# A change to a kernel

A Trainium2 kernel in raw Bass. Each change is traced through the code before it is run; then its result is given, and at the end why.

## The inputs

The reference program's inputs, by name, type and shape:

~~~text
L0_attn_x: float32 [16, 256, 128]
L0_attn_Wq: float32 [128, 1024]
L0_attn_Wkv: float32 [128, 2048]
L0_attn_Wo: float32 [1024, 128]
L0_attn_bo: float32 [128]
L0_ffn_router_W: float32 [128, 15]
L0_ffn_router_b: float32 [15]
L0_ffn_sW1: float32 [128, 128]
L0_ffn_sb1: float32 [128]
L0_ffn_sW2: float32 [128, 128]
L0_ffn_sb2: float32 [128]
L0_ffn_eW1: float32 [15, 128, 128]
L0_ffn_eb1: float32 [15, 128]
L0_ffn_eW2: float32 [15, 128, 128]
L0_ffn_eb2: float32 [15, 128]
L0_c: float32 [16, 128]
L0_wmod: float32 [128, 768]
L1_attn_w_qs: float32 [128, 1024]
L1_attn_w_ks: float32 [128, 1024]
L1_attn_w_vs: float32 [128, 1024]
L1_attn_w_rel_pos_k: float32 [192, 1024]
L1_attn_rel_embed_bias: float32 [1, 8, 1, 128]
L1_attn_rel_pos_bias: float32 [1, 8, 1, 128]
L1_attn_w_out: float32 [1024, 128]
L1_attn_b_out: float32 [128]
L1_ffn_w12: float32 [8, 512, 128]
L1_ffn_w3: float32 [8, 128, 256]
L1_ffn_gate_w: float32 [8, 128]
L1_c: float32 [16, 128]
L1_wmod: float32 [128, 768]
L2_attn_Wqkv: float32 [128, 384]
L2_attn_Wproj: float32 [128, 128]
L2_ffn_gate_w1: float32 [128, 128]
L2_ffn_gate_b1: float32 [128]
L2_ffn_gate_w2: float32 [8, 128]
L2_ffn_gate_b2: float32 [8]
L2_ffn_W1: float32 [512, 128]
L2_ffn_b1: float32 [512]
L2_ffn_W2: float32 [128, 512]
L2_ffn_b2: float32 [128]
L2_ffn_TW1: float32 [8, 512, 128]
L2_ffn_Tb1: float32 [8, 512]
L2_ffn_TW2: float32 [8, 128, 512]
L2_ffn_Tb2: float32 [8, 128]
L2_c: float32 [16, 128]
L2_wmod: float32 [128, 768]
L3_attn_W_q: float32 [128, 128]
L3_attn_W_k: float32 [128, 128]
L3_attn_W_v: float32 [128, 128]
L3_attn_W_o: float32 [128, 128]
L3_ffn_router_w: float32 [128, 8]
L3_ffn_w_gate: float32 [8, 128, 64]
L3_ffn_w_up: float32 [8, 128, 64]
L3_ffn_w_down: float32 [8, 64, 128]
L3_ffn_ws_gate: float32 [128, 128]
L3_ffn_ws_up: float32 [128, 128]
L3_ffn_ws_down: float32 [128, 128]
L3_c: float32 [16, 128]
L3_wmod: float32 [128, 768]
~~~

## The kernel

This version passes the check below. Parts that the changes do not touch are left out, as marked.

~~~python
import math
from contextlib import ExitStack
import numpy as np
import concourse.bass as bass
from concourse import mybir
F32 = mybir.dt.float32
BF16 = mybir.dt.bfloat16
F32R = mybir.dt.float32r
ALU = mybir.AluOpType
ACT = mybir.ActivationFunctionType
AX_X = mybir.AxisListType.X
NB = 16
# ... lines 13 to 23 left out
        self.item = base + s // per
        self.count = base * per + s
        self.p = s % per
    def shift(self, by):
        return Step(self.base, self.s + by, self.per)
# ... lines 29 to 31 left out
    def ring(self, n):
        return self.s % n
# ... lines 34 to 41 left out
def wait(eng, sem, step, each=1, extra=0, item=False):
    if not step.real:
        return
    n = (step.item if item else step.count) * each + each - extra
    eng.wait_ge(sem, n)
# ... lines 47 to 51 left out
def signals(nc, ctx, prefix, names):
    sems = {x: nc.alloc_semaphore(f"{prefix}{x}") for x in names}
    def give_back():
        nc.clear_and_free_semaphores(list(sems.values()))
# ... lines 56 to 78 left out
def cut_hT(act, n, at, ready, rounded):
    wait(act, ready, at, item=True)
    r = at.s // at.per % 2
    act.copy(n.hT2[:, r, 0, :], n.hT[:, r, :]).then_inc(rounded, 1)
def cut_hT_rest(pool, n, at, rounded, rest_ready):
    wait(pool, rounded, at, item=True)
# ... lines 85 to 111 left out
def add_residual(dve, n, at, y, gate, bias, chain, per_item, parts, chain0=2):
# ... lines 113 to 129 left out
def residual_by_pool(pool, n, at, y, gate, y_ready, each, weighted, added, item=False):
    wait(pool, added, at.shift(-at.per), item=True)
    wait(pool, y_ready, at, each, item=item)
    g = gate[:, at.item, :].unsqueeze(1).to_broadcast([P, NT, P])
    pool.tensor_tensor(n.delta[:], y, g, ALU.mult).then_inc(weighted, 1)
    wait(pool, weighted, at, item=True)
    pool.tensor_tensor(n.x[:, at.item, :, :], n.x[:, at.item, :, :], n.delta[:], ALU.add).then_inc(added, 1)
def row_stats(dve, n, at, added):
    wait(dve, added, at, item=True)
# ... lines 139 to 141 left out
def prologue(nc, d, k, first):
    with ExitStack() as ctx:
# ... lines 144 to 154 left out
        with nc.Block() as block:
            @block.sync
            def _(sp):
# ... lines 158 to 164 left out
                load_weights(sp, nc, k, d, first)
# ... lines 166 to 168 left out
                load_gate(sp, k, first)
# ... lines 170 to 228 left out
def load_weight_piece(sp, k, d, phase, piece):
    at = 0
    for name, shape, parts in WEIGHTS[phase]:
        size, cuts = int(np.prod(shape)), PIECES.get(name, 1)
        if 0 <= piece < cuts:
            part = size // cuts
            whole = d[name]
            if cuts > 1:
                whole = whole[:, piece * part:(piece + 1) * part]
            sp.dma_start(k.arena[phase % 2][0:parts, at + piece * part:at + (piece + 1) * part], whole
# ... lines 239 to 243 left out
    at, views = 0, {}
# ... lines 245 to 279 left out
def attention0(nc, d, k):
    phase, PER = 0, 8
# ... lines 282 to 285 left out
    with ExitStack() as ctx:
# ... lines 287 to 300 left out
        o_ps, y_ps = k.banks[6], k.banks[7]
        names = ("chain", "var", "std", "rstd", "xn", "ht_mm", "ht", "ht_rounded", "ht_cut", "A_mm", "A_rounded", "A_cut",
                 "xA_mm", "xA_rounded", "xA", "v", "s_mm",
                 "nmax", "masked", "exp", "den", "rec", "p", "pT_mm", "pT0", "pT1", "o_mm", "oT", "y_mm", "res")
        s = signals(nc, ctx, "a0_", names)
        LAST, LEAD, LAG = PER - 1, 6, 4
        def halves(x, i, first, end):
            return [x[:, i, part, first:end] for part in range(2)]
        with nc.Block() as block:
# ... lines 310 to 320 left out
            def _(act):
# ... lines 322 to 326 left out
                def step(at):
                    nx, b1, b2, b3 = at.shift(1), at.shift(-1), at.shift(-2), at.shift(-3)
                    def exps(h):
# ... lines 330 to 333 left out
                        act.activation(p[:, at.ring(4), h, 0:P], s_ps[h][:, 0:P], ACT.Exp,
                                       bias=nmax[:, r, h, 0:1], accum_out=sums[:, r, h, 0:1])
                        act.activation(p[:, at.ring(4), h, P:C], s_ps[h][:, T:2 * T], ACT.Exp,
                                       bias=nmax[:, r, h, 1:2], accum_out=sums[:, r, h, 1:2]).then_inc(s["exp"], 1)
                    if b3.real:
                        wait(act, s["o_mm"], b3)
                        wait(act, s["y_mm"], b3.shift(-2))
                        act.copy(oT[:, b3.ring(2), :], o_ps[:, 0:T]).then_inc(s["oT"], 1)
                    if b2.real:
                        wait(act, s["pT_mm"], b2, 2)
                        wait(act, s["o_mm"], b2.shift(-2))
                        act.copy(pT[:, b2.ring(2), 1, :], pT_ps[1][:, 0:C]).then_inc(s["pT1"], 1)
# ... lines 346 to 351 left out
                    if nx.real:
                        wait(act, s["s_mm"], nx.shift(-2), 2)
                        for h in range(2):
                            wait(act, s["xA_mm"], nx, 2, 1 - h)
                            act.copy(xA[:, 2 * nx.ring(2) + h, 0, :], xA_ps[h][:, 0:T]).then_inc(s["xA_rounded"], 1)
                        wait(act, s["o_mm"], nx.shift(-4))
                        act.copy(v[:, nx.ring(4)], xA_ps[1][:, T:2 * T].rearrange("p (t d) -> p t d", t=NT)).then_inc(s["v"], 1)
# ... lines 359 to 364 left out
            def _(pe):
# ... lines 366 to 372 left out
                def step(at):
                    nx, b1, b2, b3 = at.shift(1), at.shift(-1), at.shift(-2), at.shift(-3)
# ... lines 375 to 416 left out
                    if b2.real:
# ... lines 418 to 422 left out
                        for j in range(NT):
                            for h in range(2):
                                mm = pe.matmul(o_ps[64 * h:64 * h + 64, j * P:T],
# ... lines 426 to 428 left out
                        mm.then_inc(s["o_mm"], 1)
                    if b3.real:
                        wait(pe, s["oT"], b3)
                        before = b3.shift(-PER)
                        if b3.p == 0 and before.real:
                            pe.wait_ge(s["chain"], before.item * 3 + 3)
                        for t in range(NT):
                            mm = pe.matmul(y_ps[:, t * P:(t + 1) * P], oT[:, b3.ring(2), t * P:(t + 1) * P],
                                           w["wo0"][:, b3.p, :], start=(b3.p == 0 and t == 0),
                                           stop=(b3.p == LAST), skip_group_check=True)
# ... lines 439 to 441 left out
            def _(dve):
# ... lines 443 to 454 left out
                def step(at):
                    nx, b1, b2, b3 = at.shift(1), at.shift(-1), at.shift(-2), at.shift(-3)
                    ended = b3.real and b3.p == LAST
# ... lines 458 to 462 left out
                    if b2.real:
                        wait(dve, s["pT_mm"], b2, 2, 1)
                        wait(dve, s["o_mm"], b2.shift(-2))
# ... lines 466 to 495 left out
                    if ended:
                        wait(dve, s["y_mm"], b3)
                        residual(b3, "bias")
                    if ended:
                        residual(b3, "gate")
# ... lines 501 to 505 left out
def build(nc, d, out, phases, first=0):
    with ExitStack() as ctx:
        k = Shared()
        k.norms = Norms(nc, ctx)
        k.psum = ctx.enter_context(nc.psum_tensor("bank", [P, 8 * 512], F32))
# ... lines 511 to 524 left out
        prologue(nc, d, k, first)
# ... lines 526 to 537 left out
def softmax_top(dve, s, spare, at, E, K, r, b, acc_each=1, transposed=True):
# ... lines 539 to 556 left out
    before = at.shift(-at.per)
# ... lines 558 to 576 left out
def ffn0(nc, d, k):
    phase, PER, E, K = 1, 16, 15, 3
    n = k.norms
    w = weights(k, phase)
    with ExitStack() as ctx:
# ... lines 582 to 594 left out
        with nc.Block() as block:
# ... lines 596 to 609 left out
            def _(act):
                std_of_rows(act, n, s["var"], s["std"])
                act.wait_ge(k.weights_in[phase], 16 * weight_pieces(phase))
                for e in range(0, PER, 4):
                    act.copy(e1w[:, e:e + 4, 0, :], w["e1w"][:, e:e + 4, :]).then_inc(s["w_rounded"], 1)
                def step(at):
# ... lines 616 to 627 left out
                    if at.p == 9 and ni.real:
                        wait(act, s["nmax"], ni, item=True)
                        for t in range(NT):
                            i = act.activation(b["e"][:, t, :], b["logits"][:, t, :], ACT.Exp, bias=b["nmax"][:, t:t + 1],
                                               accum_out=b["sums"][:, t:t + 1])
                        i.then_inc(s["rexp"], 1)
                    if at.p == 13 and ni.real:
                        wait(act, s["cwT_mm"], ni, item=True)
                        wait(act, s["y_mm"], at.shift(-14))
                        act.copy(cwT[:, r, :], cwT_ps[0:16, 0:T]).then_inc(s["cwT"], 1)
                walk(act, PER, 2, 12, 2, step)
            @block.tensor
            def _(pe):
                pe.wait_ge(k.weights_in[phase], 16 * weight_pieces(phase))
                def step(at):
                    nx, ni = at.shift(1), at.shift(PER)
                    if nx.real:
# ... lines 645 to 649 left out
                        matmul3(pe, h_ps[nx.ring(2)][:, 0:T], [e1w[:, nx.p, part, :] for part in range(2)],
                                [n.hT2[:, nx.s // PER % 2, part, :] for part in range(2)]).then_inc(s["h_mm"], 1)
# ... lines 652 to 736 left out
def attention1(nc, d, k):
    phase, PER = 2, 8
# ... lines 739 to 743 left out
    with ExitStack() as ctx:
# ... lines 745 to 769 left out
        s_ps, pT_ps, o_ps, y_ps = k.banks[4:8]
        names = ("chain", "var", "std", "rstd", "xn", "ht_mm", "ht", "ht_rounded", "ht_cut", "bias_mm", "bias", "r_mm",
                 "r_row", "r_out", "r_in", "A_mm", "A_rounded", "A_cut", "WW_mm", "WW", "R_mm", "R_rounded", "R_cut",
                 "xA_mm", "xA_rounded", "xA", "v_mm", "v", "pos_mm", "pos", "s_mm", "sc", "nmax", "exp", "rec", "p",
                 "pT_mm", "pT", "o_mm", "oT", "y_mm", "res")
# ... lines 775 to 778 left out
        def halves(x, i, first, end):
            return [x[:, i, part, first:end] for part in range(2)]
        with nc.Block() as block:
# ... lines 782 to 809 left out
            def _(act):
                std_of_rows(act, n, s["var"], s["std"])
                def round_R(h):
                    act.wait_ge(s["R_mm"], h + 1)
                    act.copy(R[:, h, 0, :], k.banks[4 + h % 2][:]).then_inc(s["R_rounded"], 1)
# ... lines 815 to 826 left out
                def step(at):
                    n1, n2, b2, b3 = at.shift(1), at.shift(2), at.shift(-2), at.shift(-3)
                    if b3.real:
                        wait(act, s["o_mm"], b3)
                        wait(act, s["y_mm"], b3.shift(-2))
                        act.copy(oT[:, b3.ring(2), :], o_ps[:, 0:T]).then_inc(s["oT"], 1)
                    if b2.real:
                        wait(act, s["pT_mm"], b2)
                        wait(act, s["o_mm"], b2.shift(-2))
                        act.copy(pT[:, b2.ring(2)], pT_ps[:].rearrange("p (j q) -> p j q", j=NT)
# ... lines 837 to 842 left out
                    if n1.real:
                        wait(act, s["v_mm"], n1)
                        wait(act, s["o_mm"], n1.shift(-4))
                        act.copy(v[:, n1.ring(4)], v_ps[:, 0:T].rearrange("p (t d) -> p t d", t=NT)
# ... lines 847 to 853 left out
                    if at.real:
# ... lines 855 to 857 left out
                        for t in range(NT):
                            i = act.activation(p[:, at.ring(4), t, :], p[:, at.ring(4), t, :], ACT.Exp, bias=nmax[:, r, t:t + 1],
# ... lines 860 to 863 left out
            def _(pe):
# ... lines 865 to 903 left out
                def step(at):
                    n1, n2, b2, b3 = at.shift(1), at.shift(2), at.shift(-2), at.shift(-3)
# ... lines 906 to 943 left out
                    if b3.real:
                        wait(pe, s["oT"], b3)
                        before = b3.shift(-PER)
                        if b3.p == 0 and before.real:
                            pe.wait_ge(s["chain"], before.item * 3 + 3)
                        for t in range(NT):
                            mm = pe.matmul(y_ps[:, t * P:(t + 1) * P], oT[:, b3.ring(2), t * P:(t + 1) * P],
                                           w["wo1"][:, b3.p, :], start=(b3.p == 0 and t == 0), stop=(b3.p == LAST),
                                           skip_group_check=True)
                        mm.then_inc(s["y_mm"], 1)
                    if n2.real:
                        wait(pe, s["pos"], n2.shift(-1))
                        for t in range(NT):
                            first = P if t == 0 else 0
                            mm = matmul3(pe, pos_ps[t][:, 0:PITCH], halves(n.hT2, n2.s // PER % 2, t * P, (t + 1) * P),
                                         halves(R, n2.p, first, first + PITCH))
                        mm.then_inc(s["pos_mm"], 1)
                    if b2.real:
# ... lines 962 to 964 left out
                        for j in range(NT):
                            mm = pe.matmul(o_ps[:, 0:T], v[:, b2.ring(4), j, :], pT[:, b2.ring(2), j, :],
                                           start=(j == 0), stop=(j == 1))
                        mm.then_inc(s["o_mm"], 1)
                walk(pe, PER, 2, LEAD, LAG, step)
            @block.vector
            def _(dve):
# ... lines 972 to 996 left out
                def step(at):
                    n2, b1, b3 = at.shift(2), at.shift(-1), at.shift(-3)
                    ended = b3.real and b3.p == LAST
# ... lines 1000 to 1032 left out
                    if n2.real:
                        wait(dve, s["pos_mm"], n2)
                        wait_ring(dve, written, n2.shift(-2))
                        for t in range(NT):
                            first = P if t == 0 else 0
                            i = dve.tensor_tensor(pos[:, n2.ring(2), t, :], pos_ps[t][:, 0:PITCH],
                                                  r_rows[:, n2.p, first:first + PITCH], ALU.add)
                        i.then_inc(s["pos"], 1)
                    if ended:
                        wait(dve, s["y_mm"], b3)
                        residual(b3, "bias")
                    if ended:
                        residual(b3, "gate")
                walk(dve, PER, 2, LEAD, LAG, step)
def ffn1(nc, d, k):
    phase, PER, E = 3, 8, 8
# ... lines 1049 to 1051 left out
    with ExitStack() as ctx:
# ... lines 1053 to 1065 left out
        part = sb("part", [P, NT, E])
# ... lines 1067 to 1074 left out
        with nc.Block() as block:
# ... lines 1076 to 1090 left out
            def _(act):
                std_of_rows(act, n, s["var"], s["std"])
                act.wait_ge(k.weights_in[phase], 16 * weight_pieces(phase))
                for e in range(E):
                    act.copy(w12[:, e, 0, :], w["w12"][:, e, :]).then_inc(s["w_rounded"], 1)
# ... lines 1096 to 1111 left out
            def _(pe):
                pe.wait_ge(k.weights_in[phase], 16 * weight_pieces(phase))
                def step(at):
                    nx, ni = at.shift(1), at.shift(PER)
                    if nx.real:
# ... lines 1117 to 1120 left out
                        hT = [n.hT2[:, nx.s // PER % 2, part, :] for part in range(2)]
                        def cols(c):
                            return [w12[:, nx.p, part, c * P:(c + 1) * P] for part in range(2)]
# ... lines 1124 to 1156 left out
            def _(dve):
# ... lines 1158 to 1166 left out
                def step(at):
# ... lines 1168 to 1197 left out
                    if at.p == 5 and ni.real:
# ... lines 1199 to 1203 left out
                        for t in range(NT):
                            i = dve.tensor_scalar(part[:, t, :], is_top[:, 1, t, :], second[:, t:t + 1], None, ALU.mult)
                        i.then_inc(s["cw"], 1)
                        dve.wait_ge(s["cw"], 2 * ni.item + 1)
                        for t in range(NT):
                            i = dve.scalar_tensor_tensor(out=cw[:, (at.s // PER + 1) % 2, t, :], in0=is_top[:, 0, t, :],
                                                         scalar=tilt[:, t:t + 1], in1=part[:, t, :], op0=ALU.mult,
# ... lines 1211 to 1231 left out
def rope_attention(nc, d, k, phase):
    PER, H, DH, PARTS, G = 4, 16, 8, 3, 4
# ... lines 1234 to 1242 left out
    with ExitStack() as ctx:
# ... lines 1244 to 1258 left out
        shift = sb("shift", [P, 2, NT, SHIFTS, 2 * G], BF16)
# ... lines 1260 to 1264 left out
        s_ps, sT_ps, o_ps, misc_ps = k.psum[:, 0:6 * T], k.psum[:, 6 * T:12 * T], k.banks[6], k.banks[7]
        names = ("chain", "var", "std", "rstd", "xn", "ht_mm", "ht", "q_mm", "q_terms", "k_mm", "k_terms", "cut",
                 "written_q", "written_k", "v_mm", "v", "s_mm", "nmax", "shift_hi", "shift", "shiftT_mm", "shiftT",
                 "sT_mm", "exp", "causal", "spare", "o_mm", "o", "back_mm", "rec", "on", "oT_mm", "oT", "y_mm", "res", "blank", "v0", "ones_set",
# ... lines 1269 to 1288 left out
        with nc.Block() as block:
            @block.sync
            def _(sp):
# ... lines 1292 to 1300 left out
                    wait(sp, written[0], at, 16, item=True)
                    wait(sp, written[1], at, 16 * PARTS, item=True)
                    sem, heads = stacked[place(at)][half], slice(8 * half, 8 * half + 8)
                    q_rows = bass.AP(cut_q.tensor, place(at) * QROWS * H * T + 8 * half * T,
                                     [[H * T, QROWS], [0, PARTS], [1, 8 * T]])
                    k_rows = bass.AP(cut_k.tensor, place(at) * (QROWS - 1) * H * T + 8 * half * T,
                                     [[0, PARTS], [H * T, QROWS - 1], [1, 8 * T]])
                    sp.dma_start(stack[0:ROWS + PARTS, place(at), 0, heads].rearrange("r h t -> r (h t)"), q_rows
                                 ).then_inc(sem, 16)
                    sp.dma_start(stack[0:ROWS, place(at), 1, heads].rearrange("r h t -> r (h t)"), k_rows
                                 ).then_inc(sem, 16)
                def shift_rows(at, half):
                    wait(sp, s["shiftT"], at, 2, 1 - half, item=True)
                    sp.dma_start(stack[ROWS:ROWS + SHIFTS, place(at), 0, 8 * half:8 * half + 8], shiftT[:, half]
                                 ).then_inc(shifted[place(at)][half], 16)
                def write(at, which):
                    if which:
                        for a, done in enumerate((6, 9, 10)):
                            wait(sp, s["cut"], at, 10, 10 - done, item=True)
                            k_rows = bass.AP(cut_k.tensor, (place(at) * (QROWS - 1) + a) * H * T,
                                             [[PARTS * H * T, DH], [T, H], [1, T]])
                            sp.dma_start(k_rows, cut[:, a, 1]).then_inc(written[1], 16)
                    else:
                        wait(sp, s["cut"], at, 10, 5, item=True)
                        sp.dma_start(cut_q[place(at), 0:QROWS - 1].rearrange("(a r) h t -> (r h) a t", a=PARTS), cut[:, :, 0]
                                     ).then_inc(written[0], 16)
                sp.wait_ge(s["ones_set"], 1)
                sp.wait_ge(s["blank"], 2)
                for x in range(2):
                    sp.dma_start(stack[ROWS:ROWS + SHIFTS, x, 1], constant_rows(ones, H)).then_inc(s["ones_in"], 16)
                for x in range(2):
                    sp.dma_start(cut_q[x, QROWS - 1:QROWS], constant_rows(zeros, H)).then_inc(s["zeros_in"], 16)
                sp.wait_ge(s["zeros_in"], 32)
                def step(at):
                    ni, pi = at.shift(PER), at.shift(-PER)
                    if at.p == 0:
                        if at.real:
                            wait(sp, s["sT_mm"], at.shift(-5), 2)
                            fill(at, 1)
                        if pi.real:
                            shift_rows(pi, 1)
                        if ni.real:
                            write(ni, 0)
                    if at.p == 1 and ni.real:
                        write(ni, 1)
                    if at.p == 2:
                        if ni.real:
                            wait(sp, s["sT_mm"], at.shift(-5), 2)
                            fill(ni, 0)
                        if at.real:
                            shift_rows(at, 0)
                    if isinstance(at.base, int) and at.base == 0:
                        prefetch_piece(at.s)
                walk(sp, PER, 4, LEAD, LAG, step)
            @block.gpsimd
            def _(pool):
                for x in range(2):
                    pool.memset(stack[:, x].rearrange("p a h t -> p (a h t)").bitcast(F32), 0.0).then_inc(s["blank"], 1)
                pool.memset(spare[:], 0.0).then_inc(s["spare"], 1)
                pool.wait_ge(s["spare"], 1)
                def cut_up(which, at, terms_ready):
                    def link(i, m):
                        i.then_inc(s["cut"], 1)
                        if m < 5:
                            pool.wait_ge(s["cut"], at.item * 10 + 5 * which + m)
                    wait(pool, terms_ready, at, item=True)
                    wait(pool, written[which], at.shift(-PER), 16 * PARTS if which else 16, item=True)
                    x, y, c = terms[:, which, 0, :], terms[:, which, 1, :], cut[:, :, which, :]
                    link(pool.tensor_tensor(c[:, 0], x, y, ALU.add), 1)
                    link(pool.tensor_tensor(rotated[:, which], x, y, ALU.add), 2)
                    link(pool.tensor_tensor(rest[:, which], rotated[:, which], c[:, 0], ALU.subtract), 3)
                    link(pool.tensor_tensor(c[:, 1], rotated[:, which], c[:, 0], ALU.subtract), 4)
                    link(pool.tensor_tensor(c[:, 2], rest[:, which], c[:, 1], ALU.subtract), 5)
                def clear_future(at):
                    whole = p[:, at.ring(2)]
                    for part, (first, stride) in enumerate(((0, T), (4 * T, P))):
                        blocks = bass.AP(whole.tensor, whole.offset + first, [list(whole.ap[0]), [stride, 4], [1, P]])
                        wait(pool, s["exp"], at, 2, 1 - part)
                        pool.wait_ge(s["spare"], at.count * 2 + part + 1)
                        pool.tensor_tensor(spare[:, 1:2], spare[:, 0:1], spare[:, 0:1], ALU.add).then_inc(s["spare"], 1)
# ... lines 1381 to 1393 stand in the diff
                std_of_rows(act, n, s["var"], s["std"])
                def shift_out(at, half):
                    wait(act, s["shiftT_mm"], at, 2, 1 - half, item=True)
                    before = at.shift(-PER)
                    wait_turn(act, shifted, before, half, 16)
# ... lines 1399 to 1405 stand in the diff
                        if ni.real:
                            if isinstance(at.base, int) and at.base == 0 and at.s == 1 - PER:
                                act.wait_ge(s["v0"], 2)
                            wait(act, s["v_mm"], ni, item=True)
                            wait(act, s["o_mm"], at.shift(-3 * PER + 2))
                            for t in range(NT):
                                i = act.copy(v_places(ni.s // PER % 4, t, 0),
                                             misc_ps[:, t * P:(t + 1) * P].rearrange("p (g c x) -> p g c x", g=G, c=4))
                            i.then_inc(s["v"], 1)
                        if pi2.real:
                            wait(act, s["o_mm"], pi2.shift(3 - pi2.p))
                            wait(act, s["back_mm"], pi2.shift(-PER), item=True)
                            act.copy(o[:], o_ps[:]).then_inc(s["o"], 1)
                        if ni2.real:
                            wait(act, s["ht_mm"], ni2, item=True)
                            wait(act, s["v_mm"], ni, item=True)
                            modulated(act, k, phase, ni2, misc_ps[:, 0:T], n.hT[:, 0, :], s["ht"])
                    if at.p == 2 and at.real:
                        shift_out(at, 0)
                    if at.p == 3 and pi2.real:
# ... lines 1426 to 1436 stand in the diff
            def _(pe):
                pe.wait_ge(k.weights_in[phase], 16 * weight_pieces(phase))
                def projections(which, sem):
                    for c in range(2):
                        mm = pe.matmul(misc_ps[:, c * T:(c + 1) * T], w["wqk"][:, 2 * which + c, :], n.hT[:, 0, :],
                                       start=True, stop=True)
                    mm.then_inc(sem, 1)
                def shifts_back(at, half):
                    wait(pe, s["shift"], at, 2, 1 - half, item=True)
                    for t in range(NT):
                        mm = pe.transpose(misc_ps[:].bitcast(BF16)[0:SHIFTS * 2 * G, t * P:(t + 1) * P],
                                          shift[:, half, t].rearrange("p a h -> p (a h)"), k.ident_bf[:])
                    mm.then_inc(s["shiftT_mm"], 1)
                def operand(at, which, c):
                    return stack[:, place(at), which, 4 * at.p + c]
                def scores(at):
                    if isinstance(at.base, int) and at.base == 0 and at.s == 0:
                        pe.wait_ge(s["ones_in"], 32)
                    if at.p % 2 == 0:
                        wait_turn(pe, stacked, at, at.p // 2, FILLS * 16)
                    wait(pe, s["nmax"], at.shift(-1), 2, 1)
                    for c in range(4):
                        pe.matmul(s_ps[:, c * P:(c + 1) * P], operand(at, 0, c)[:, 0:P], operand(at, 1, c)[:, 0:P],
                                  start=(c == 0), stop=False, skip_group_check=True)
                    pe.matmul(s_ps[:, 0:4 * P], k.ident_bf[:], k.causal4[:], start=False, stop=True,
                              skip_group_check=True).then_inc(s["s_mm"], 1)
                    wait(pe, s["nmax"], at.shift(-1), 2)
                    for pair in range(2):
                        bank = s_ps[:, (1 + pair) * 2 * T:(2 + pair) * 2 * T]
                        for j in range(2):
                            c = 2 * pair + j
                            pe.matmul(bank[:, j * T:(j + 1) * T], operand(at, 0, c)[:, P:T], operand(at, 1, c),
                                      start=(j == 0), stop=False, skip_group_check=True)
                        mm = pe.matmul(bank.rearrange("p (j a q) -> p j a q", j=2, a=2)[:, :, 1, :], k.ident_bf[:],
                                       k.causal4[:, 0:2, :], start=False, stop=True, skip_group_check=True)
                    mm.then_inc(s["s_mm"], 1)
                def scores_by_key(at):
                    if at.p % 2 == 0:
                        wait_turn(pe, shifted, at, at.p // 2, 16)
                    wait(pe, s["exp"], at.shift(-1), 2, 1)
                    for pair in range(2):
                        bank = sT_ps[:, pair * 2 * T:(1 + pair) * 2 * T]
                        for j in range(2):
                            c = 2 * pair + j
                            mm = pe.matmul(bank[:, j * T:(j + 1) * T], operand(at, 1, c)[:, 0:P], operand(at, 0, c),
                                           start=True, stop=True)
                    mm.then_inc(s["sT_mm"], 1)
                    wait(pe, s["exp"], at.shift(-1), 2)
                    bank = sT_ps[:, 4 * T:6 * T]
                    for c in range(4):
                        mm = pe.matmul(bank[:, c * P:(c + 1) * P], operand(at, 1, c)[:, P:T], operand(at, 0, c)[:, P:T],
                                       start=True, stop=True)
                    mm.then_inc(s["sT_mm"], 1)
                def values(at):
                    if at.p == 0:
                        wait(pe, s["v"], at, item=True)
                        wait(pe, s["o"], at.shift(-PER), item=True)
                    b, r = at.p // 2, at.ring(2)
                    wait(pe, s["causal"], at, 2, 1)
                    for c in range(4):
                        pe.matmul(o_ps[32 * c:32 * c + 32, b * T:(b + 1) * T], v_window(at, 0, c),
                                  p[:, r, c * T:(c + 1) * T], start=(at.p == 0), stop=False, skip_group_check=True)
                    wait(pe, s["causal"], at, 2)
                    for c in range(4):
                        mm = pe.matmul(o_ps[32 * c:32 * c + 32, b * T + P:(b + 1) * T], v_window(at, 1, c),
                                       p[:, r, 4 * T + c * P:4 * T + (c + 1) * P], start=False, stop=(at.p == 3),
                                       skip_group_check=True)
# ... lines 1504 to 1510 stand in the diff
                        wait(pe, s["k_terms"], ni, item=True)
                        wait(pe, s["chain"], pi2.shift(-PER), 2, -1, item=True)
                        shifts_back(pi, 1)
                    if at.p == 1 and ni2.real:
                        wait(pe, s["xn"], ni2, item=True)
                        wait(pe, s["v"], ni, item=True)
                        for t in range(NT):
                            mm = pe.transpose(misc_ps[:, t * P:(t + 1) * P], n.xn[:, t, :], k.ident[:])
                        mm.then_inc(s["ht_mm"], 1)
                    if at.p == 2 and at.real:
                        wait(pe, s["on"], pi2, item=True)
                        wait(pe, s["ht"], ni2, item=True)
                        shifts_back(at, 0)
                    if at.p == 3 and pi2.real:
                        wait(pe, s["on"], pi2, item=True)
                        wait(pe, s["q_terms"], ni2, item=True)
                        wait(pe, s["shiftT"], at, 2, 1, item=True)
# ... lines 1528 to 1543 stand in the diff
                        for t in range(NT):
                            mm = pe.matmul(misc_ps[:, t * P:(t + 1) * P], n.hT[:, 0, t * P:(t + 1) * P], w["wv"][:],
                                           start=True, stop=True)
                        mm.then_inc(s["v_mm"], 1)
                    if at.p == 1 and pi2.real:
                        wait(pe, s["o"], pi2, item=True)
                        wait(pe, s["chain"], pi2.shift(-PER), 2, -1, item=True)
                        wait(pe, s["ht"], ni2, item=True)
                        wait(pe, s["v"], ni, item=True)
                        wait(pe, s["shiftT"], pi, 2, item=True)
                        for t in range(NT):
                            for b in range(2):
                                mm = pe.transpose(misc_ps[:, t * T + b * P:t * T + (b + 1) * P],
                                                  o[:, b * T + t * P:b * T + (t + 1) * P], k.ident[:])
                        mm.then_inc(s["back_mm"], 1)
                    if at.p == 2 and ni2.real:
                        wait(pe, s["ht"], ni2, item=True)
                        wait(pe, s["on"], pi2, item=True)
                        wait(pe, s["shiftT"], at, 2, 1, item=True)
                        projections(0, s["q_mm"])
                    if at.p == 3 and ni2.real:
                        wait(pe, s["q_terms"], ni2, item=True)
                        wait(pe, s["chain"], pi2, 2, -1, item=True)
                        projections(1, s["k_mm"])
                walk(pe, PER, 4, LEAD, LAG, step)
            @block.vector
            def _(dve):
                dve.memset(zeros[:], 0.0)
                dve.memset(ones[:], 1.0).then_inc(s["ones_set"], 1)
                start_norms(dve, n, s)
                dve.wait_ge(k.weights_in[phase], 16 * weight_pieces(phase))
                dve.wait_ge(k.gate_in[phase], 16 * GATE_PIECES)
                def blank_values():
                    dve.memset(v[:], 0.0).then_inc(s["v0"], 1)
                    dve.wait_ge(s["v0"], 1)
                    for x in range(4):
                        for t in range(NT):
                            i = dve.memset(v_places(x, t, DH), 1.0)
                    i.then_inc(s["v0"], 1)
                def rotation_terms(which, at, mm, table, done):
                    wait(dve, mm, at, item=True)
                    wait(dve, s["cut"], at.shift(-PER), 10, 5 - 5 * which, item=True)
                    dve.tensor_tensor(terms[:, which], misc_ps[:].rearrange("p (c t) -> p c t", c=2), table, ALU.mult
                                      ).then_inc(done, 1)
                def residual(item, part):
                    return add_residual(dve, n, item, misc_ps[:, 0:T].rearrange("p (t d) -> p t d", t=NT),
                                        k.gate[phase % 2], None, s["chain"], 2, (part,))
                def split_shift(at, half):
                    wait(dve, s["nmax"], at.shift(1 + 2 * half - at.p), 2)
                    wait(dve, s["shiftT_mm"], at.shift(-PER), 2, 1 - half, item=True)
                    dve.tensor_copy(shift[:, half, :, 0, :], nmax[:, half]).then_inc(s["shift_hi"], 1)
                    wait(dve, s["shift_hi"], at, 2, 1 - half, item=True)
                    dve.tensor_tensor(shift[:, half, :, 1, :], nmax[:, half], shift[:, half, :, 0, :], ALU.subtract
                                      ).then_inc(s["shift"], 1)
                def step(at):
                    ni, ni2, pi, pi2, pi3 = (at.shift(j * PER) for j in (1, 2, -1, -2, -3))
                    if at.p == 0 and pi.real:
                        split_shift(pi, 1)
                    if at.p == 0 and ni.real:
                        rotation_terms(1, ni, s["k_mm"], w["rope_k"], s["k_terms"])
                    if at.p == 2 and pi2.real:
                        back = misc_ps[:].rearrange("p (t u x) -> p t u x", t=NT, u=H)
                        wait(dve, s["back_mm"], pi2, item=True)
                        dve.reciprocal(rec[:], back[:, :, :, DH]).then_inc(s["rec"], 1)
                        wait(dve, s["rec"], pi2, item=True)
                        wait(dve, s["oT_mm"], pi2.shift(-PER), item=True)
                        dve.tensor_tensor(on[:].rearrange("p t (u x) -> p t u x", u=H), back[:, :, :, 0:DH],
                                          rec[:].unsqueeze(3).to_broadcast([P, NT, H, DH]), ALU.mult).then_inc(s["on"], 1)
                    if at.p == 2 and at.real:
                        split_shift(at, 0)
                    if at.p == 3 and ni2.real:
                        rotation_terms(0, ni2, s["q_mm"], w["rope_q"], s["q_terms"])
                    if at.real:
                        half, of = at.p // 2, slice(4 * (at.p % 2), 4 * (at.p % 2) + 4)
                        wait(dve, s["s_mm"], at, 2, 1)
                        dve.tensor_reduce(nmax[:, half, 0, of], s_ps[:, 0:2 * T].rearrange("p (c q) -> p c q", c=4), AX_X,
                                          ALU.max, negate=True).then_inc(s["nmax"], 1)
                        wait(dve, s["s_mm"], at, 2)
                        dve.tensor_reduce(nmax[:, half, 1, of], s_ps[:, 2 * T:6 * T].rearrange("p (c q) -> p c q", c=4), AX_X,
                                          ALU.max, negate=True).then_inc(s["nmax"], 1)
# ... lines 1624 to 1626 left out
                    if at.p == 0 and ni2.real:
                        normalise(dve, n, ni2, s["ht_mm"], s["xn"])
                    if isinstance(at.base, int) and at.base == 0 and at.s == -PER - 1:
                        blank_values()
                    if at.p == 3 and pi2.real:
                        wait(dve, s["y_mm"], pi2, item=True)
                        residual(pi2, "gate")
# ... lines 1634 to 1640 left out
    phase, PER, E = 5, 4, 8
# ... lines 1642 to 1767 left out
def ffn3(nc, d, k):
    phase, PER, E, K = 7, 5, 8, 6
    n = k.norms
    w = weights(k, phase)
    with ExitStack() as ctx:
# ... lines 1773 to 1785 left out
        with nc.Block() as block:
# ... lines 1787 to 1795 left out
            def _(act):
                std_of_rows(act, n, s["var"], s["std"])
                def step(at):
# ... lines 1799 to 1808 left out
                    if at.p == 2 and ni.real:
                        wait(act, s["nmax"], ni, item=True)
                        wait(act, s["top"], ni.shift(-PER), 5, item=True)
                        for t in range(NT):
                            i = act.activation(b["e"][:, t, :], rt_ps[:, t * E:(t + 1) * E], ACT.Exp,
# ... lines 1814 to 2004 left out
~~~

## The check

Each version is built for the chip and then run in the instruction-level simulator with its race detector on. The run must end, and the outputs must be finite and agree with the reference within bounds. A version can fail by a data race, a semaphore race, a deadlock, NaN or inf, wrong values, a read of memory that it has not written, or a refusal by the build. The simulator fills memory that was never written with NaN and refuses most reads of bytes that still belong to an earlier tile.

## Change 1, to the kernel above

~~~diff
--- before.py
+++ after.py
@@ -1381,13 +1381,13 @@
                         pool.affine_select(blocks, blocks, [[0, 4], [1, P]], ALU.is_ge, 0.0, base=0,
                                            channel_multiplier=-1).then_inc(s["causal"], 1)
                 def step(at):
-                    ni, ni2, b4 = at.shift(PER), at.shift(2 * PER), at.shift(-4)
+                    ni, ni2, b3 = at.shift(PER), at.shift(2 * PER), at.shift(-3)
                     if at.p == 3 and ni2.real:
                         cut_up(0, ni2, s["q_terms"])
                     if at.p == 0 and ni.real:
                         cut_up(1, ni, s["k_terms"])
-                    if b4.real:
-                        clear_future(b4)
+                    if b3.real:
+                        clear_future(b3)
                 walk(pool, PER, 4, LEAD, LAG, step)
             @block.scalar
             def _(act):
@@ -1399,7 +1399,7 @@
                     act.copy(shiftT[:, half], misc_ps[:].bitcast(BF16)[0:SHIFTS * 2 * G, 0:T]).then_inc(s["shiftT"], 1)
                 def step(at):
                     ni, ni2, pi = at.shift(PER), at.shift(2 * PER), at.shift(-PER)
-                    pi2, b4 = at.shift(-2 * PER), at.shift(-4)
+                    pi2, b3 = at.shift(-2 * PER), at.shift(-3)
                     if at.p == 0 and pi.real:
                         shift_out(pi, 1)
                     if at.p == 1:
@@ -1426,11 +1426,11 @@
                         wait(act, s["oT_mm"], pi2, item=True)
                         wait(act, s["y_mm"], pi2.shift(-PER), item=True)
                         act.copy(oT[:], misc_ps[:, 0:T]).then_inc(s["oT"], 1)
-                    if b4.real:
-                        wait(act, s["o_mm"], b4.shift(-2))
+                    if b3.real:
+                        wait(act, s["o_mm"], b3.shift(-2))
                         for part, (first, end) in enumerate(((0, 4 * T), (4 * T, 6 * T))):
-                            wait(act, s["sT_mm"], b4, 2, 1 - part)
-                            act.activation(p[:, b4.ring(2), first:end], sT_ps[:, first:end], ACT.Exp
+                            wait(act, s["sT_mm"], b3, 2, 1 - part)
+                            act.activation(p[:, b3.ring(2), first:end], sT_ps[:, first:end], ACT.Exp
                                            ).then_inc(s["exp"], 1)
                 walk(act, PER, 4, LEAD, LAG, step)
             @block.tensor
@@ -1504,7 +1504,7 @@
                     mm.then_inc(s["o_mm"], 1)
                 def step(at):
                     ni, ni2, pi, pi2 = at.shift(PER), at.shift(2 * PER), at.shift(-PER), at.shift(-2 * PER)
-                    b4, b5 = at.shift(-4), at.shift(-5)
+                    b3, b4 = at.shift(-3), at.shift(-4)
                     if at.real:
                         scores(at)
                     if at.p == 0 and pi.real:
@@ -1528,16 +1528,16 @@
                         for t in range(NT):
                             mm = pe.transpose(misc_ps[:, t * P:(t + 1) * P], on[:, t, :], k.ident[:])
                         mm.then_inc(s["oT_mm"], 1)
-                    if b4.real:
-                        scores_by_key(b4)
+                    if b3.real:
+                        scores_by_key(b3)
                     if at.p == 3 and pi2.real:
                         wait(pe, s["oT"], pi2, item=True)
                         for t in range(NT):
                             mm = pe.matmul(misc_ps[:, t * P:(t + 1) * P], oT[:, t * P:(t + 1) * P], w["wproj"][:],
                                            start=True, stop=True)
                         mm.then_inc(s["y_mm"], 1)
-                    if b5.real:
-                        values(b5)
+                    if b4.real:
+                        values(b4)
                     if at.p == 0 and ni.real:
                         wait(pe, s["shiftT"], pi, 2, item=True)
                         wait(pe, s["k_terms"], ni, item=True)
~~~

### Trace

1. The diff, hunk by hunk.
   - Pool `step`: `b4` (shift -4) becomes `b3` (shift -3), so `clear_future` runs one step earlier. It touches `p`, `spare`, and semaphores `exp`, `spare`, `causal`.
   - Scalar `step` head: the name `b4` becomes `b3`.
   - Scalar exponentials: `b3` replaces `b4`. They touch `sT_ps`, `p[:, ring(2)]`, and semaphores `o_mm`, `sT_mm`, `exp`.
   - Tensor `step` head: `b4, b5` become `b3, b4`.
   - Tensor body: `scores_by_key` goes from lag 4 to lag 3 and `values` from lag 5 to lag 4. They touch `sT_ps`, `o_ps`, `stack`, `v`, `p`, and semaphores `shifted`, `exp`, `sT_mm`, `v`, `o`, `causal`, `o_mm`.
   - The sync and vector programs are not edited.

2. Is the shift row present when `scores_by_key` runs one step sooner? For item i, p = 0 now runs at step 4i+3. `shift_rows(at, 0)` runs at step 4i+2, fed by `split_shift(at, 0)`, `shifts_back(at, 0)` and `shift_out(at, 0)`, all under `at.p == 2`. For p = 2 the step is 4i+5. Half 1 is moved under `at.p == 0` of the next item, at step 4i+4. Both come earlier in program order, and `wait_turn(pe, shifted, at, at.p // 2, 16)` holds the reader. This closes.

3. Could a refill of `stack` overtake a reader? `fill(at, 1)` at step 4i waits for `sT_mm` of step index 4i-5, which is item i-2, p = 3. Assuming `place` alternates over two slots, as the arrays of two suggest, that is the slot's last reader of half 1. `fill(ni, 0)` at step 4i+2 waits for 4i-3, item i-1, p = 1, the last reader of half 0. These waits name absolute steps, so an earlier reader only meets them sooner.

4. The two-slot `p` and the single `sT_ps`. The exponentials of step index x wait for `o_mm` of x-2, the previous user of `p` slot x % 2. `scores_by_key(x)` waits for `exp` of x-1, first part then both, before it overwrites the two parts of `sT_ps`. `clear_future` waits for `exp` of the same x, and `values` for `causal` of the same x. All of these follow the renamed step, so the data orders stay closed.

5. Does the earlier `values` wait for something produced later? Its lines are:
   `if at.p == 0:` / `wait(pe, s["v"], at, item=True)` / `wait(pe, s["o"], at.shift(-PER), item=True)`.
   In the old order, `values(b5)` with p = 0 came when 4i+1-5 = 4i-4, that is at a step with `at.p == 1`. Now `values(b4)` with p = 0 comes at step 4i, `at.p == 0`, for item i-1. It waits for `o` of item i-2.

6. Who signals `o` of item i-2? Only the scalar engine, in its `at.p == 1` block: `act.copy(o[:], o_ps[:]).then_inc(s["o"], 1)` with `pi2 = at.shift(-2 * PER)`. That is item i-2 at step 4i+1. Earlier in the same block stands, under `if ni.real:`, `wait(act, s["v_mm"], ni, item=True)` with ni = item i+1. So the scalar queue cannot reach the copy of `o` for i-2 before `v_mm` of item i+1.

7. Who signals `v_mm` of item i+1? The tensor program does so at step 4i, in the block `if at.p == 0 and ni.real:`, through the `w["wv"]` matmuls ending in `mm.then_inc(s["v_mm"], 1)`. That block stands after `if b4.real: values(b4)`. The tensor queue is in program order here: the Trainium skill's TensorE page lets only a weight load be pulled ahead, while matmuls start and complete in program order, and a semaphore wait in the stream stands before the later ones.

8. Numbers for i = 2, step 8.
   - Tensor: `scores` of 8, `shifts_back` of item 1 half 1, `scores_by_key` of 5, then `values` of 4 (item 1, p = 0). It waits for `v` >= 2, given by the scalar at step 1, and for `o` >= 1 (item 0, count 0 + 1).
   - Scalar at step 8: `shift_out` of item 1, then exponentials of 5, which need `o_mm` of 3 (tensor step 7) and `sT_mm` of 5 (just issued). It reaches step 9.
   - Scalar at step 9: ni = item 3, so it waits for `v_mm` >= 4. The tensor has issued items 0, 1 and 2, at steps -4, 0 and 4, giving 3.
   - `v_mm` of item 3 lies behind the blocked `values(4)`. `o` of item 0 lies behind the blocked scalar wait.

9. Could either wait be skipped or met otherwise? At i = 2 both items 0 and 3 are within NB = 16, so `pi2.real` and `ni.real` hold and `wait` does not return early. No other printed line increments `o` or `v_mm`. At i = 1 the wait for `o` names item -1 and is skipped by `if not step.real`, so items before this pass. At the other end, i = 15 has no ni and would not form the cycle, but the run never gets there.

10. Check against the old version, to be sure the cycle is new. At step 8 `values(b5)` was index 3, item 0, p = 3, with no wait on `o`. The matmuls for item 3 followed and gave `v_mm` = 4. The scalar at step 9 copied `v`, then `o` of item 0, and the tensor at step 9 ran `values(4)` with `o` already coming. The one-step move inverts exactly this order.

11. Remaining places. `o_ps` is still guarded by `s["o"]`, so no overwrite race arises. The scalar copy's `o_mm` wait for 4i-5 is met at tensor step 4i-1. The trailing steps of `walk` cover lag 4 wherever they covered lag 5. No new operand form appears.

12. Forecast: the data hazards close, but tensor `values` of item 1 waits for `o` of item 0, while the scalar waits for `v_mm` of item 3 queued behind that same `values`. The cycle holds on every schedule, at step 8 of the first `rope_attention`, so the run should stop in a deadlock.

Verdict before the run: it deadlocks (chance of passing: 3 in 100).

### Result

The version deadlocked.

~~~text
DeadlockException: Deadlock detected!
simulate(): machine quiescent with 12 timeline(s) still parked — deadlock:
  Core 0: ACT waits for PE, PE waits for ACT.
  The program has branches, so an instruction said to be still to come may never run.
  Core 0: ACT is stuck at I-16894 (TensorCopy, kernel.py:1412): a4_v_mm (Sem131) is 3 and must be >= 4. PE I-17837 (Matmult, kernel.py:1545) would add 1, but comes 11 instructions after I-17824, where PE is stuck; 8 more instructions would add to it.
  Core 0: PE is stuck at I-17824 (EventSemaphore, just before kernel.py:1497): a4_o (Sem144) is 0 and must be >= 1. ACT I-16897 (TensorCopy, kernel.py:1418) would add 1, but comes 2 instructions after I-16894, where ACT is stuck; 11 more instructions would add to it.
  Core 0: PL is stuck at I-16064 (EventSemaphore, just before kernel.py:1380): a4_exp (Sem140) is 12 and mus
~~~

## Trying a fix

Steps 5 to 8 found this: PE before line 1497 has `a4_o` 0, needs 1; ACT at line 1412 has `a4_v_mm` 3, needs 4. The message is cut at PL. A repair must let ACT signal `o` before waiting for `v_mm`; swapping its two copies keeps both new lags.

~~~diff
--- before.py
+++ after.py
@@ -1404,4 +1404,8 @@
                         shift_out(pi, 1)
                     if at.p == 1:
+                        if pi2.real:
+                            wait(act, s["o_mm"], pi2.shift(3 - pi2.p))
+                            wait(act, s["back_mm"], pi2.shift(-PER), item=True)
+                            act.copy(o[:], o_ps[:]).then_inc(s["o"], 1)
                         if ni.real:
                             if isinstance(at.base, int) and at.base == 0 and at.s == 1 - PER:
@@ -1413,8 +1417,4 @@
                                              misc_ps[:, t * P:(t + 1) * P].rearrange("p (g c x) -> p g c x", g=G, c=4))
                             i.then_inc(s["v"], 1)
-                        if pi2.real:
-                            wait(act, s["o_mm"], pi2.shift(3 - pi2.p))
-                            wait(act, s["back_mm"], pi2.shift(-PER), item=True)
-                            act.copy(o[:], o_ps[:]).then_inc(s["o"], 1)
                         if ni2.real:
                             wait(act, s["ht_mm"], ni2, item=True)
~~~

At scalar step 9 the copy of `o` needs `o_mm` of index 3, given by the tensor program at step 7, and its `back_mm` wait is skipped. `values(4)` then passes and `v_mm` of item 3 follows. The swapped copies read different banks, write different tensors, and keep their waits. The remaining risk is a second ordering fault in the shortened pipeline, likely only through left-out lines; it weighs little. Chance of passing: 88 in 100.

The patched version passed the check.

The check passed, so the run confirms that the reordered scalar block breaks the cycle and that no second fault showed; nothing was run on a chip. The try said that a repair must let ACT signal `o` before waiting for `v_mm`, which is too strict: by the printed waits, issuing the `w["wv"]` matmuls before `values(b4)` on PE would break this cycle too, though that was not run. The patch cures the fault and keeps both new lags. It gives up only that the copy of `v` may precede the copy of `o`. The head of the scalar's `at.p == 0` work would be another place for the `o` copy, by the printed waits.

## Why change 1 failed

The rule comes from the code and the message: two in-order streams must not each wait for a later instruction of the other. Before the change, at lag 5, `values` of index 4 ran at step 9, after the `w["wv"]` matmuls of step 8. The Trainium skill's page on hangs lists unsatisfiable semaphore waits as a cause, so a chip would hang too; not run there.

The trace in hindsight. Steps 5 to 8 decided it, and they hold. Recounted, the parked `a4_exp` of 12 also fits step 8, since indices 0 to 5 give two increments each. Step 3 rested on an assumption, "Assuming `place` alternates over two slots", and step 11 on the left-out `walk` when it said the trailing steps cover lag 4. The failing run stopped before it could confirm either one; the patched version passed with the same lags.

To carry over. When a software-pipelined stage is moved earlier, take each semaphore it waits for, find the producer's step, and check whether the producer's queue first waits, directly or through other queues, for something that the moved stage's own queue issues after it.
